# A change to a kernel

A Trainium2 kernel in raw Bass. Each change is traced through the code before it is run; then its result is given, and at the end why.

## The inputs

From the reference program:

~~~python
kernel_name = 'mk_xattn_seq_d4_seqx_r4_0947b1'
~~~

The reference program's inputs, by name, type and shape:

~~~text
x: float32 [4, 512, 256]
ctx_1024: float32 [4, 512, 256]
mask_BxSxS_ik0: int32 [4, 512, 512]
mask_BxSxS2_if1: int32 [4, 512, 512]
mask_BxSxS2_ik0: int32 [4, 512, 512]
L0_xattn_Wq1: float32 [16, 256, 16]
L0_xattn_Wk1: float32 [16, 256, 16]
L0_xattn_Wv1: float32 [16, 256, 16]
L0_xattn_Wq2: float32 [16, 256, 16]
L0_xattn_Wk2: float32 [16, 256, 16]
L0_xattn_Wv2: float32 [16, 256, 16]
L0_xattn_ln1_g: float32 [256]
L0_xattn_ln1_b: float32 [256]
L0_xattn_ln2_g: float32 [256]
L0_xattn_ln2_b: float32 [256]
L0_xattn_ln3_g: float32 [256]
L0_xattn_ln3_b: float32 [256]
L0_xattn_fc1_w: float32 [256, 256]
L0_xattn_fc1_b: float32 [256]
L0_xattn_fc2_w: float32 [256, 256]
L0_xattn_fc2_b: float32 [256]
L1_xattn_norm1_w: float32 [256]
L1_xattn_norm2_w: float32 [256]
L1_xattn_norm3_w: float32 [256]
L1_xattn_sa_wq: float32 [256, 256]
L1_xattn_sa_wk: float32 [256, 256]
L1_xattn_sa_wv: float32 [256, 256]
L1_xattn_sa_wo: float32 [256, 256]
L1_xattn_ca_wq: float32 [256, 256]
L1_xattn_ca_wk: float32 [256, 256]
L1_xattn_ca_wv: float32 [256, 256]
L1_xattn_ca_wo: float32 [256, 256]
L1_xattn_gate_w: float32 [8, 256]
L1_xattn_exp_w1: float32 [8, 1024, 256]
L1_xattn_exp_w2: float32 [8, 256, 1024]
L1_xattn_sh_w1: float32 [1024, 256]
L1_xattn_sh_w2: float32 [256, 1024]
L2_xattn_sa_wq: float32 [256, 256]
L2_xattn_sa_bq: float32 [256]
L2_xattn_sa_wk: float32 [256, 256]
L2_xattn_sa_bk: float32 [256]
L2_xattn_sa_wv: float32 [256, 256]
L2_xattn_sa_bv: float32 [256]
L2_xattn_sa_wo: float32 [256, 256]
L2_xattn_sa_bo: float32 [256]
L2_xattn_ca_wq: float32 [256, 256]
L2_xattn_ca_bq: float32 [256]
L2_xattn_ca_wk: float32 [256, 256]
L2_xattn_ca_bk: float32 [256]
L2_xattn_ca_wv: float32 [256, 256]
L2_xattn_ca_bv: float32 [256]
L2_xattn_ca_wo: float32 [256, 256]
L2_xattn_ca_bo: float32 [256]
L2_xattn_ff_w1: float32 [256, 1024]
L2_xattn_ff_b1: float32 [1024]
L2_xattn_ff_w2: float32 [1024, 256]
L2_xattn_ff_b2: float32 [256]
L2_xattn_ln1_g: float32 [256]
L2_xattn_ln1_b: float32 [256]
L2_xattn_ln2_g: float32 [256]
L2_xattn_ln2_b: float32 [256]
L2_xattn_ln3_g: float32 [256]
L2_xattn_ln3_b: float32 [256]
L3_xattn_Wq: float32 [256, 256]
L3_xattn_bq: float32 [256]
L3_xattn_Wk: float32 [256, 256]
L3_xattn_bk: float32 [256]
L3_xattn_Wv: float32 [256, 256]
L3_xattn_bv: float32 [256]
L3_xattn_gamma: float32 [256]
L3_xattn_beta: float32 [256]
~~~

## The kernel

This version passes the check below. Parts that the changes do not touch are left out, as marked.

~~~python
from contextlib import ExitStack
import concourse.bass as bass
from concourse import mybir
F32 = mybir.dt.float32
F32R = mybir.dt.float32r
BF16 = mybir.dt.bfloat16
I32 = mybir.dt.int32
U32 = mybir.dt.uint32
ALU = mybir.AluOpType
ACT = mybir.ActivationFunctionType
AX = mybir.AxisListType
B, S, D = 4, 512, 256
P = 128
KB = D // P
QT = S // P
NT = B * QT
E, HID = 8, 4 * D
HB = HID // P
SLOTS = 512
G = SLOTS // P
GS = 2 * G
BIG = float(2 ** 66)
WQ, WK, WV, WO, WEND = 0, 256, 512, 768, 1024
SELW = 512 + 64
PARTS = ((0, 0), (1, 0), (0, 1))
ROW_HIGH, ROW_PEN, ROW_LOW = 3, 7, 35
class Stage:
    def __init__(self, name, dk=16, causal=False, mask=None, length=False, kv="self", rms=False,
                 wo=False, bias=False, ln=True, eps=1e-5):
        self.name, self.dk, self.causal, self.mask, self.length = name, dk, causal, mask, length
        self.kv, self.rms, self.wo, self.bias, self.ln, self.eps = kv, rms, wo, bias, ln, eps
        self.heads = D // dk
        self.slot = 2 * dk
        self.per_group = P // self.slot
        self.couples = self.per_group // 2
        self.halves = QT * self.couples
    def width(self, qt):
        return (qt + 1) * P if self.causal else S
    def since(self, kb):
        return kb * P if self.causal else 0
    def place(self, u, x):
        if self.dk == 16:
            return slice(x % 2 * 64, x % 2 * 64 + 64), 2 * u + x // 2
        return slice(0, P), 2 * u + x
ATT = [
    Stage("L0 self", causal=True, length=True),
    Stage("L0 cross", length=True, kv="mctx"),
    Stage("L1 self", mask=0, rms=True, wo=True, ln=False),
    Stage("L1 cross", mask=1, kv="ctx", rms=True, wo=True, ln=False),
    Stage("L2 self", mask=2, wo=True, bias=True),
    Stage("L2 cross", mask=1, kv="ctx", wo=True, bias=True),
    Stage("L3", dk=32, causal=True, kv="ctx", bias=True, eps=1e-6),
]
SL = 2 * P
TILES = (2 * NT * P + E * (SL - 1)) // SL
HALVES = 2 * TILES
class Feed:
    def __init__(self, hb, masked=False):
        self.hb, self.masked = hb, masked
        self.width = hb * P * 2 * KB
        self.chunks = self.width // S
        self.blocks = QT * hb
        self.ahead = 2
FEED = {"f0": Feed(D // P, masked=True), "f2": Feed(HB)}
ORDER = ["a0", "a1", "f0", "a2", "a3", "moe", "a4", "a5", "f2", "a6"]
BLOCKS = [["a0", "a1"], ["f0"], ["a2", "a3"], ["moe"], ["a4", "a5"], ["f2"], ["a6"]]
class Signal:
    def __init__(self, sem, per, unit=1, after=None):
        self.sem, self.per, self.unit, self.base = sem, per, unit, {}
        total = self.start = 1 if unit == 1 else 0
        for st in ORDER:
            self.base[st] = total
            total += (per.get(st, 0) * B + (after or {}).get(st, 0)) * unit
        self.total = total
    def at(self, st, b, k):
        b, off = b if isinstance(b, tuple) else (b, 0)
        per = self.per.get(st, 0) * self.unit
        return b * per + (self.base[st] + off * per + k * self.unit)
class Tally:
    def __init__(self, sem, unit=1):
        self.sem, self.unit, self.count, self.value = sem, unit, 0, {}
    def mark(self, *key):
        self.count += self.unit
        self.value[key] = self.count
    def at(self, *key):
        return self.sem, self.value.get(key, 0)
def times(b, n, more=0):
    b, off = b if isinstance(b, tuple) else (b, 0)
    return b * n + (off * n + more)
def timetable(a):
    h, out = a.halves, []
    step = h // 4
    for qt in range(QT):
        out += [(2 + qt, "on", -1, qt), (3 + qt, "ot", -1, qt), (4 + qt, "y", -1, qt),
                (qt + (5 if a.wo else 3), "ln", -1, qt)]
    for u in range(QT):
        out += [(u * h + 1, "oT", 0, u - 1), (u * h, "stack", 0, u + 3),
                (u * h, "split", 0, u + 1), (u * h + 1, "m", 0, u + 1), (u * h + 1, "mrows", 0, u + 1)]
    out += [(1, "qz", 1, 0), (4, "len", 1, 0), (7, "pen", 1, 0),
            (h + 3, "qz", 1, 1), (h + 6, "len", 1, 1), (h + 7, "pen", 1, 1)]
    out += [(4, "maskld", 1, 0), (7, "maskcv", 1, 0),
            (9, "maskld", 1, 1), (13, "maskcv", 1, 1)]
    out += [(h + 1, "q", 1, 1), (h + 2 * step, "k", 1, 1), (2 * h + 1, "V", 1, 0), (2 * h + 2 * step, "V", 1, 1)]
    out += [(2 * h + n * step, "mT", 1, n) for n in range(QT)]
    out += [(2 * h, "cnld", 2, 0), (2 * h, "tokens", 2, 0), (2 * h + 2 * step, "norms", 2, 0),
            (2 * h + 3 * step, "kvld", 2, 0), (3 * h, "x", 2, 0), (3 * h, "x", 2, 1)]
    out += [(3 * h + step, "c", 2, 0), (3 * h + step, "c", 2, 1), (3 * h + 2 * step, "q", 2, 0),
            (3 * h + 3 * step, "k", 2, 0)]
    out += [(0, "wload", 0, 0), (1, "wscale", 0, 0), (2 * h + 3, "rawload", 0, 0)]
    return out
def wanted(work, a, st, b, first):
    n = int(st[1:])
    return {"ot": a.wo, "y": a.wo, "ln": a.ln, "len": a.length, "qz": a.length, "pen": a.length, "maskld": a.mask is not None,
            "maskcv": a.mask is not None, "mT": a.mask is not None, "cnld": a.kv == "mctx",
            "c": a.kv == "mctx", "kvld": a.kv == "ctx", "tokens": a.rms or a.length, "norms": a.rms,
            "wload": b == 1 and 1 <= n < len(ATT) - 1, "wscale": b == 2 and n < len(ATT) - 1,
            "rawload": b == 2 and first and st != "a6"}.get(work, True)
def schedule(stages, base):
    units = [(st, b) for st in stages for b in range(B)]
    end = base + len(units)
    halves = ATT[int(stages[0][1:])].halves
    couples = halves // QT
    for j in range(4 * base - 6, 4 * end + 2):
        m, u = divmod(j, 4)
        def there(g):
            return base <= g // 4 < end
        beside = {}
        for t, work, ahead, n in timetable(ATT[int(stages[0][1:])]):
            beside.setdefault(t, []).append((work, ahead, n))
        for h in range(halves):
            if there(j):
                yield ("ST", j, h)
            if there(j + 2):
                yield ("S", j + 2, h)
            if there(j):
                yield ("exp", j, h)
            for work, ahead, n in beside.get(u * halves + h, []):
                if work in ("oT", "stack", "split", "m", "mrows"):
                    if there(4 * m + n):
                        yield (work, 4 * m + n, 0)
                    continue
                k = m + ahead
                if base <= k < end:
                    st, b = units[k - base]
                    if wanted(work, ATT[int(st[1:])], st, b, st == stages[0]):
                        yield (work, k, n)
            kb = h // couples - 1
            if h % couples == 0:
                if kb >= 0 and there(j):
                    yield ("PV", j, kb)
                if kb < 0 and there(j - 1):
                    yield ("PV", j - 1, QT - 1)
RINGED = {"x": "AD", "c": "AD", "q": "DD", "k": "DD", "V": "AA", "len": "AA", "m": "AA", "on": "DDDD",
          "ot": "AAAA", "y": "DDDD", "mT": "AAAA"}
def build(nc, io, ctx):
    def sb(name, shape, dt):
        return ctx.enter_context(nc.sbuf_tensor(name, shape, dt))
    def sem(name):
        return ctx.enter_context(nc.semaphore(name))
    def signal(name, unit=1, after=None, **per):
        out = {}
        for key, n in per.items():
            for st in ORDER:
                if st == key or (key == "feed" and st[0] == "f"):
                    out[st] = n(st) if callable(n) else n
        return Signal(sem(name), out, unit, after)
    def tally(name, unit=1):
        return Tally(sem(name), unit)
    att = {f"a{n}": s for n, s in enumerate(ATT)}
    X = sb("X", [P, NT, D], F32)
    wt = sb("wt", [P, 2, KB, WEND], F32)
    wcol = sb("wcol", [P, 2, 6], F32)
    wrow = sb("wrow", [P, 2, 4, D], F32)
    raw = sb("raw", [P, 2 * KB * HID], F32)
    wcolf = sb("wcolf", [P, HB], F32)
    wrowf = sb("wrowf", [P, 3, D], F32)
    y = sb("y", [P, 2, D], F32)
    xh = sb("xh", [P, 2, D], F32)
    junk = sb("junk", [P, D], F32)
    identf = sb("identf", [P, P], F32)
    identb = sb("identb", [P, P], BF16)
    causal = sb("causal", [P, P], BF16)
    gw = sb("gw", [P, KB, E], F32)
    norm3 = sb("norm3", [P, KB], F32)
    iota8 = sb("iota8", [P, E], F32)
    selz = sb("selz", [P, 32], F32)
    epsilon = sb("epsilon", [P, 2], F32)
    eps_of = {eps: epsilon[:, n:n + 1] for n, eps in enumerate((1e-5, 1e-6))}
    minus_half = sb("minus_half", [P, 4], F32)
    keep = sb("keep", [P, 2, NT], F32)
    bn = sb("bn", [P, 2, 6], F32)
    mv = sb("mv", [P, 2, 2], F32)
    ve = sb("ve", [P, 2, 1], F32)
    rstd = sb("rstd", [P, 2, 1], F32)
    ss = sb("ss", [P, QT], F32)
    ms = sb("ms", [P, QT], F32)
    rs4 = sb("rs4", [P, QT], F32)
    SB = [ctx.enter_context(nc.psum_tensor(f"scores{n}", [P, 2, S], F32)) for n in range(2)]
    RB = [ctx.enter_context(nc.psum_tensor(f"ring{n}", [P, S], F32)) for n in range(3)]
    OB = ctx.enter_context(nc.psum_tensor("outputs", [P, S], F32))
    RING = [SB[n // 2][:, n % 2, :] for n in range(4)]
    OUTS = [RB[0], RB[1], OB, RB[2]]
    c_first = sem("c_first")
    c_const = sem("c_const")
    c_x0 = sem("c_x0")
    c_x = sem("c_x")
    c_w = [sem("c_weights0"), sem("c_weights1")]
    c_ready = sem("c_ready")
    c_blank = sem("c_blank")
    c_fixed = sem("c_fixed")
    c_static = sem("c_static")
    c_ring = tally("c_ring")
    c_rA = tally("c_rA")
    c_rD = tally("c_rD")
    c_st = tally("c_st")
    c_exp = tally("c_exp")
    c_pv = tally("c_pv")
    c_oT = tally("c_oT")
    c_hi = tally("c_hi")
    c_split = tally("c_split")
    c_stack = [tally(f"c_stack{n}", 16) for n in range(4)]
    c_mrows = [tally("c_mrows0", 16), tally("c_mrows1", 16)]
    c_keep = tally("c_keep")
    c_squares = tally("c_squares")
    c_sums = tally("c_sums")
    c_normed = tally("c_normed")
    c_cn = tally("c_cn", 16)
    c_cs = tally("c_cs")
    c_kv = tally("c_kv", 16)
    c_mask = tally("c_mask", 16)
    c_maskb = tally("c_maskb")
    c_swap = tally("c_swap", 16)
    c_selz = sem("c_selz")
    c_qz = tally("c_qz")
    c_pen = tally("c_pen")
    c_mean = tally("c_mean")
    c_root = tally("c_root")
    c_centred = tally("c_centred")
    c_done = tally("c_done")
    c_out = tally("c_out", 16)
    c_var = signal("c_var", feed=QT)
    c_rstd = signal("c_rstd", feed=QT)
    c_xh = signal("c_xh", feed=QT)
    c_xout = signal("c_xout", feed=QT)
    def counted(name, f):
        return Signal(sem(name), {}, 1, {st: f(FEED[st]) for st in FEED})
    token_blocks = {st: QT * KB for st in FEED}
    c_raw = sem("c_raw")
    c_rawb = sem("c_rawb")
    c_turned = Signal(sem("c_turned"), {}, 1, token_blocks)
    c_thigh = Signal(sem("c_thigh"), {}, 1, token_blocks)
    c_tlow = Signal(sem("c_tlow"), {}, 1, token_blocks)
    c_whigh = counted("c_whigh", lambda f: f.chunks)
    c_wlow = counted("c_wlow", lambda f: f.chunks)
    c_hid = counted("c_hid", lambda f: f.blocks)
    c_high = counted("c_high", lambda f: f.blocks)
    c_low = counted("c_low", lambda f: f.blocks)
    c_h = counted("c_h", lambda f: NT)
    c_hD = counted("c_hD", lambda f: NT)
    m_zero = sem("m_zero")
    m_cleared = sem("m_cleared")
    m_route = sem("m_route")
    m_square = sem("m_square")
    m_mean = sem("m_mean")
    m_xs = sem("m_xs")
    m_store = sem("m_store")
    m_turned = sem("m_turned")
    m_thigh = sem("m_thigh")
    m_tlow = sem("m_tlow")
    m_gwsplit = sem("m_gwsplit")
    m_logits = sem("m_logits")
    m_gap = sem("m_gap")
    m_gate = sem("m_gate")
    m_mask = sem("m_mask")
    m_rank = sem("m_rank")
    m_tiles = sem("m_tiles")
    m_onehot = sem("m_onehot")
    m_inverse = sem("m_inverse")
    m_index = sem("m_index")
    m_whigh = sem("m_whigh")
    m_wlow = sem("m_wlow")
    m_hid = sem("m_hid")
    m_high = sem("m_high")
    m_low = sem("m_low")
    m_unit = sem("m_unit")
    m_added = sem("m_added")
    m_raw = [sem(f"m_raw{c}") for c in range(4)]
    m_gather = [sem("m_gather0"), sem("m_gather1")]
    m_rows = sem("m_rows")
    m_rowhigh = sem("m_rowhigh")
    m_rowlow = sem("m_rowlow")
    m_out = sem("m_out")
    m_scaled = sem("m_scaled")
    m_scatter = sem("m_scatter")
    m_sum = [sem(f"m_sum{b}") for b in range(B)]
    m_x = sem("m_x")
    spread_rows = nc.dram_tensor("moe_tokens", (NT * P, D), F32).ap()
    total = nc.dram_tensor("moe_total", ((NT + 2) * P, D), F32).ap()
    def tile(b, qt):
        return X[:, bass.ds(times(b, QT, qt), 1), :].rearrange("p o d -> p (o d)")
    x_done = {}
    def wait_x(eng, st, b):
        before = ORDER[ORDER.index(st) - 1]
        if st == "a0":
            eng.wait_ge(*((c_x0, 16) if type(b) is int and b == 0 else (c_x, 16)))
        elif before == "moe":
            eng.wait_ge(m_x, b + 1)
        elif before[0] == "f":
            eng.wait_ge(c_xout.sem, c_xout.at(before, b, QT))
        else:
            eng.wait_ge(*x_done[before, b, QT - 1])
    def wait_weights(eng, n):
        eng.wait_ge(c_w[n % 2], 48 * (n // 2 + 1))
    def deviation(pool, st, b, qt, eps):
        r = qt % 2
        pool.wait_ge(c_var.sem, c_var.at(st, b, qt + 1))
        pool.tensor_tensor(ve[:, r, :], mv[:, r, 1:2], eps_of[eps], ALU.add)
        pool.drain()
        pool.tensor_tensor(rstd[:, r, :], ve[:, r, :], minus_half[:, 0:1], ALU.pow).then_inc(c_rstd.sem, 1)
    def gain(pool, st, b, qt, gamma, beta):
        pool.wait_ge(c_xh.sem, c_xh.at(st, b, qt + 1))
        pool.tensor_tensor(xh[:, qt % 2, :], xh[:, qt % 2, :], gamma, ALU.mult)
        pool.drain()
        pool.tensor_tensor(tile(b, qt), xh[:, qt % 2, :], beta, ALU.add).then_inc(c_xout.sem, 1)
    def moments(dve, st, b, qt):
        r = qt % 2
        dve.drain()
        dve.bn_stats(bn[:, r, :], y[:, r, :])
        dve.drain()
        dve.bn_aggr(mv[:, r, :], bn[:, r, :]).then_inc(c_var.sem, 1)
    def centre(dve, st, b, qt):
        r = qt % 2
        dve.wait_ge(c_rstd.sem, c_rstd.at(st, b, qt + 1))
        dve.wait_ge(c_xout.sem, c_xout.at(st, b, max(qt - 1, 0)))
        dve.tensor_scalar(xh[:, r, :], y[:, r, :], mv[:, r, 0:1], rstd[:, r, :], ALU.subtract,
                          ALU.mult).then_inc(c_xh.sem, 1)
    def load_feed(sp, st):
        if st == "moe":
            sp.dma_start(raw[:, :], io["moew"][E:E + 1, :, :].rearrange("o p n -> (o p) n")).then_inc(c_raw, 16)
            return
        f = FEED[st]
        sp.dma_start(wcolf[:, 0:f.hb], io[f"{st}col"]).then_inc(c_rawb, 16)
        sp.dma_start(wrowf[:, :, :], io[f"{st}row"]).then_inc(c_rawb, 16)
        sp.dma_start(raw[:, 0:f.width], io[f"{st}w"]).then_inc(c_raw, 16)
    def attention_block(mem, stages):
        def sb(name, shape, dt):
            return mem.enter_context(nc.sbuf_tensor(f"{name}_{stages[0]}", shape, dt))
# ... lines 348 to 361 left out
        Q, K = stacks[:, :, 0, :], stacks[:, :, 1, :]
# ... lines 363 to 366 left out
        V = sb("V", [P, 2, QT, SLOTS], F32)
# ... lines 368 to 400 left out
        def bank(*key):
            return RB[ring[key] % 3]
        def stack_transfers():
            return 9 if length else 7
        for kind, j, n in work:
# ... lines 406 to 435 left out
            if kind == "kvld":
                c_kv.mark(j)
            if kind == "maskld":
                c_mask.mark(j, n)
            if kind == "maskcv":
                c_maskb.mark(j, n)
            if kind == "mT" and n == QT - 1:
                for _ in range(2):
                    c_swap.mark(j)
            if kind == "qz":
                c_qz.mark(j, n)
            if kind == "pen":
                c_pen.mark(j, n)
            if kind == "ln":
                c_mean.mark(j, n)
                c_root.mark(j, n)
# ... lines 452 to 454 left out
                if last and n == QT - 1:
                    c_out.mark(j)
            if kind == "y" and not att[units[j][0]].ln:
                x_done[(*units[j], n)] = c_rD.at("y", j, n)
        def scores_bank(j, h):
            return SB[((j - 4 * base) * halves + h) % 2]
        def halves_before(j, h, n):
            return divmod(j * halves + h - n, halves)
        def stage_of(m):
            st, b = units[m]
            return st, b, att[st], int(st[1:]) % 2
        @block.sync
        def _(sp):
            def weights(n):
                k = n % 2
                sp.dma_start(wt[:, k, :, :], io[f"w{n}"]).then_inc(c_w[k], 16)
                sp.dma_start(wcol[:, k, :], io[f"col{n}"]).then_inc(c_w[k], 16)
                sp.dma_start(wrow[:, k, :, :], io[f"row{n}"]).then_inc(c_w[k], 16)
            def same(src, count):
                return src.unsqueeze(1).to_broadcast([src.shape[0], count, src.shape[1]])
# ... lines 475 to 495 left out
            def minimum_rows(j):
                u = j % 4
                done = c_mrows[j % 2].sem
                sp.wait_ge(*c_rA.at("m", j, 0))
                for t in range(2):
                    sp.dma_start(stacks[ROW_HIGH:P:32, 2 * u + t, 0, :].bitcast(F32),
                                 mrow[4 * t:4 * t + 4, j % 2, :].bitcast(F32)).then_inc(done, 16)
# ... lines 503 to 523 left out
            for kind, j, n in work:
# ... lines 525 to 533 left out
                if kind == "cnld":
                    _, b, _, _ = stage_of(j)
                    sp.wait_ge(*c_ring.at("c", j - 1, 1))
                    sp.dma_start(cn[:, :, :], io["ctx"][b:b + 1, :, :]
                                 .rearrange("o (q p) d -> p (o q) d", p=P)).then_inc(c_cn.sem, 16)
                if kind == "maskld":
                    _, b, a, _ = stage_of(j)
                    sp.wait_ge(*c_maskb.at(*((j, 0) if n else (j - 1, 1))))
                    sp.dma_start(maski[:, :, :], io[f"mask{a.mask}"][b:b + 1, n * 2 * P:(n + 1) * 2 * P, :]
                                 .rearrange("o (q p) n -> p (o q) n", p=P)).then_inc(c_mask.sem, 16)
                if kind == "mT" and n == QT - 1:
                    sp.wait_ge(*c_rA.at("mT", j, n))
                    for r in range(2):
                        sp.dma_start(maskS[64 * r:64 * r + 64, j % 2, :, :],
# ... lines 548 to 553 left out
                if kind == "rawload":
                    if first:
                        sp.wait_ge(m_cleared, 32)
                    load_feed(sp, ORDER[ORDER.index(stages[-1]) + 1])
                if kind == "ln" and last and n == QT - 1:
                    _, b, _, _ = stage_of(j)
                    for t in range(QT):
# ... lines 561 to 566 left out
        def _(pool):
            def scale(n):
                a, k = ATT[n], n % 2
                wait_weights(pool, n)
                wq = wt[:, k, :, WQ:WK]
                pool.tensor_scalar(wq, wq, -a.dk ** -0.5, None, ALU.mult)
                pool.tensor_scalar(wcol[:, k, 0:KB], wcol[:, k, 0:KB], -a.dk ** -0.5, None, ALU.mult)
                pool.drain()
                pool.sem_inc(c_ready, 1)
# ... lines 576 to 591 left out
            def first_query(j, blk):
                if j == 0 and blk == 0:
                    pool.wait_ge(c_selz, 1)
                pool.wait_ge(*c_hi.at("q", j, blk))
                pool.wait_ge(*c_rD.at("q", j, blk))
                pool.wait_ge(*c_ring.at("len", j - 1, blk))
                pool.tensor_tensor(qz[:, blk, :, :], parts[:, blk, 1::-1, 0:1].bitcast(F32).to_broadcast([P, 2, 32]),
                                   selz[:, :].unsqueeze(1).to_broadcast([P, 2, 32]), ALU.mult).then_inc(c_qz.sem, 1)
# ... lines 600 to 623 left out
            for kind, j, n in work:
# ... lines 625 to 643 left out
                if kind == "norms":
# ... lines 645 to 648 left out
                    pool.tensor_tensor(xs[:, :, :], X[:, b * QT:(b + 1) * QT, :],
                                       rs4[:, :].unsqueeze(2).to_broadcast([P, QT, D]), ALU.mult)\
                        .then_inc(c_normed.sem, 1)
                if kind == "maskcv":
                    pool.wait_ge(*c_mask.at(j, n))
                    pool.wait_ge(*c_rD.at("S", 4 * (j - 2) + 3, halves - 1, 1))
                    pool.tensor_scalar(maskb[:, j % 2, 2 * n:2 * n + 2, :], maski[:, :, :], 0.0, BIG, ALU.is_equal, ALU.mult)\
                        .then_inc(c_maskb.sem, 1)
                if kind == "ln":
                    st, b, a, k = stage_of(j)
                    r = n % 2
# ... lines 660 to 669 left out
        def _(pe):
            def bank_free(*key):
                n = ring[key]
                if n >= 3:
                    given, before = turns[n - 3]
                    pe.wait_ge(*given.at(*before))
# ... lines 676 to 689 left out
            def key_penalties(j, h):
# ... lines 691 to 694 left out
                if a.mask is not None and u == 0 and h == 0:
                    pe.wait_ge(*c_rA.at("mT", m, QT - 1))
                    pe.wait_ge(*c_swap.at(m))
                for e in range(2):
# ... lines 699 to 747 left out
            for kind, j, n in work:
# ... lines 749 to 797 left out
                if kind == "V":
                    src = xT if a.kv == "self" else kvT
                    for e in range(2):
                        t = 2 * n + e
                        for kb in range(KB):
                            last = pe.matmul(out[:, e * D:(e + 1) * D], src[:, kb, t * P:(t + 1) * P],
                                             wt[:, k, kb, WV:WO], start=(kb == 0), stop=(kb == KB - 1))
                if kind == "mT":
                    if n == 0:
                        pe.wait_ge(*c_maskb.at(j, 1))
# ... lines 808 to 810 left out
                if kind == "len":
# ... lines 812 to 814 left out
                    for part, other in PARTS:
                        last = pe.matmul(out[0:32, :], qz[:, n, part, :], parts[:, n, (high, low)[other]["k"], :],
                                         start=((part, other) == PARTS[0]), stop=((part, other) == PARTS[-1]))
                if kind == "on":
                    pe.wait_ge(*c_oT.at(4 * j + 3))
                    for g in range(G):
                        last = pe.transpose(out[:, g * P:(g + 1) * P], oT[:, g, n * P:(n + 1) * P], identf[:, :])
                if kind == "ot":
                    pe.wait_ge(*c_rD.at("on", j, n))
                    for kb in range(KB):
                        last = pe.transpose(out[:, kb * P:(kb + 1) * P], o[:, n % 2, kb * P:(kb + 1) * P],
                                            identf[:, :])
                if kind == "y":
                    pe.wait_ge(*c_rA.at("ot", j, n))
                    for kb in range(KB):
                        last = pe.matmul(out[:, 0:D], oTn[:, n % 2, kb, :], wt[:, k, kb, WO:WEND],
# ... lines 831 to 833 left out
        def _(act):
# ... lines 835 to 837 left out
            for kind, j, n in work:
# ... lines 839 to 848 left out
                if kind == "oT":
                    m, u = divmod(j, 4)
                    act.wait_ge(*c_pv.at(j, QT - 1))
                    if u == 0:
                        act.wait_ge(*c_ring.at("on", m - 1, QT - 1))
                    act.activation(oT[:, u, :], OB[:, :], ACT.Copy).then_inc(c_oT.sem, 1)
                if kind == "m":
# ... lines 856 to 858 left out
                if kind == "len":
                    act.wait_ge(*c_ring.at("len", j, n))
                    act.wait_ge(*c_pen.at(j - 1, n))
                    act.activation(energy[:, n, :], bank("len", j, n)[0:8, :], ACT.Copy).then_inc(c_rA.sem, 1)
                if kind not in ("x", "c", "q", "k", "V", "mT", "ot"):
                    continue
                st, b, a, k = stage_of(j)
# ... lines 866 to 886 left out
                if kind == "V" and not a.bias:
# ... lines 888 to 890 left out
                    act.activation(V[:, j % 2, 2 * n:2 * n + 2, :].rearrange("p t (h s) -> p t h s", s=slot)
                                   [:, :, :, 0:a.dk],
                                   bank("V", j, n)[:, :].rearrange("p (t h s) -> p t h s", t=2, s=a.dk), ACT.Copy)\
                        .then_inc(c_rA.sem, 1)
                if kind == "mT":
                    act.wait_ge(*c_ring.at("mT", j, n))
                    act.activation(maskT[:, j % 2, n, :], bank("mT", j, n)[:, :], ACT.Copy).then_inc(c_rA.sem, 1)
                if kind == "ot":
                    act.wait_ge(*c_ring.at("ot", j, n))
                    act.wait_ge(*c_ring.at("y", j, n - 2))
                    act.activation(oTn[:, n % 2, :, :].rearrange("p k n -> p (k n)"), bank("ot", j, n)[:, 0:D],
                                   ACT.Copy).then_inc(c_rA.sem, 1)
        @block.vector
        def _(dve):
            def moments_of(j, n):
                r = n % 2
                dve.drain()
                dve.bn_stats(bn[:, r, :], y[:, r, :])
                dve.drain()
                dve.bn_aggr(mv[:, r, :], bn[:, r, :]).then_inc(c_mean.sem, 1)
# ... lines 911 to 919 left out
            for kind, j, n in work:
# ... lines 921 to 937 left out
                if kind == "split":
# ... lines 939 to 943 left out
                    dve.scalar_tensor_tensor(out=mx[:, j % 2, :, 1:8:apart], in0=negm[:, j % 3, :, :], scalar=-1.0,
                                             in1=mx[:, j % 2, :, 0:8:apart].bitcast(F32), op0=ALU.mult,
                                             op1=ALU.subtract).then_inc(c_split.sem, 1)
                if kind not in ("tokens", "norms", "x", "c", "q", "k", "V", "len", "on", "y", "ln"):
                    continue
                st, b, a, k = stage_of(j)
# ... lines 950 to 982 left out
                if kind == "V" and a.bias:
# ... lines 984 to 986 left out
                    dve.tensor_tensor(V[:, j % 2, 2 * n:2 * n + 2, :].rearrange("p t (h s) -> p t h s", s=slot)
# ... lines 988 to 990 left out
                                      .to_broadcast([P, 2, heads, a.dk]), ALU.add).then_inc(c_rD.sem, 1)
                if kind == "on":
                    view = bank("on", j, n)[:, :].rearrange("p (h s) -> p h s", s=slot)
                    dve.wait_ge(*c_ring.at("on", j, n))
                    dve.reciprocal(rinv[:, :, :], view[:, :, a.dk:a.dk + 1])
                    dve.drain()
                    if a.wo:
                        dve.wait_ge(*c_ring.at("ot", j, n - 2))
                    given = o[:, n % 2, :].rearrange("p (h s) -> p h s", s=a.dk)
                    share = rinv[:, :, :].to_broadcast([P, heads, a.dk])
# ... lines 1001 to 1004 left out
                    else:
                        dve.tensor_tensor(given, view[:, :, 0:a.dk], share, ALU.mult).then_inc(c_rD.sem, 1)
                    if not a.wo:
                        dve.drain()
                        dve.tensor_tensor(y[:, n % 2, :], o[:, n % 2, :], tile(b, n), ALU.add)
                        moments_of(j, n)
                if kind == "y":
                    dve.wait_ge(*c_ring.at("y", j, n))
                    out = bank("y", j, n)[:, 0:D]
                    if not a.ln:
                        dve.tensor_tensor(tile(b, n), out, tile(b, n), ALU.add).then_inc(c_rD.sem, 1)
                    else:
# ... lines 1017 to 1019 left out
                        moments_of(j, n)
                if kind == "ln":
                    r = n % 2
                    dve.wait_ge(*c_root.at(j, n))
# ... lines 1024 to 1026 left out
    def feed_block(mem, stages):
        st = stages[0]
        f = FEED[st]
        def sb(name, shape, dt):
            return mem.enter_context(nc.sbuf_tensor(f"{name}_{st}", shape, dt))
# ... lines 1032 to 1036 left out
        def w1(part, kb, n):
            c = kb * f.hb * P + n * P
            return weights[:, part, c:c + P]
        def w2(part, n):
            c = KB * f.hb * P + n * D
            return weights[:, part, c:c + D]
        def chunk(q):
            return slice(q * S, (q + 1) * S)
        landed = 16 if st == "f0" else 48
        @block.gpsimd
        def _(pool):
            pool.wait_ge(c_rawb, 32 if st == "f0" else 64)
            for n in range(NT + 1):
                if n < NT:
                    deviation(pool, st, n // QT, n % QT, 1e-5)
                if n >= 1:
                    gain(pool, st, (n - 1) // QT, (n - 1) % QT, wrowf[:, 1, :], wrowf[:, 2, :])
# ... lines 1054 to 1152 left out
    def routed_block(mem):
        W = 2 * KB * HID
        QW = W // 4
        UNITS = QT * HB
        SHARED = UNITS
        STEPS = SHARED + 4 * TILES
        def sb(name, shape, dt):
            return mem.enter_context(nc.sbuf_tensor(f"{name}_moe", shape, dt))
# ... lines 1161 to 1194 left out
        OHW = 2 * HALVES + P
        GATHERED, SCALED = 2 * QT * D, 3 * QT * D
        def xs(b):
            return area[:, b * QT * D:(b + 1) * QT * D].rearrange("p (q d) -> p q d", q=QT)
        def onehot(k):
            part = area[:, k % 2 * QT * OHW:(k % 2 + 1) * QT * OHW].rearrange("p (t c) -> p t c", t=QT)
            return (part[:, :, 0:HALVES], part[:, :, HALVES:2 * HALVES], part[:, :, 2 * HALVES:OHW],
                    part[:, :, 0:2 * HALVES])
        def gathered(i, j):
            c = GATHERED + (i % 2 * 2 + j) * D
            return area[:, c:c + D]
        def scaled(i, j):
            c = SCALED + (i % 2 * 2 + j) * D
            return area[:, c:c + D]
        def quarter(c):
            return slice(c * QW, (c + 1) * QW)
        def w1(i, part, kb, n):
            c = kb * HID + n * P
            return weights[:, (i + 1) % 2, part, c:c + P]
        def w2(i, part, n):
            c = KB * HID + n * D
            return weights[:, (i + 1) % 2, part, c:c + D]
        def step(s):
            return (-1, s) if s < SHARED else divmod(s - SHARED, 4)
        def unit_out(t):
            return OUTS[t][:, 0:D]
        def tile_out(i, j):
            return OUTS[2 * (i % 2) + j][:, 0:D]
        TURN = RING[3]
# ... lines 1224 to 1226 left out
        RANK_AT, INVERSE_AT, ROWS_AT = 6, 15, 1
# ... lines 1228 to 1264 left out
            def gather(i):
                for j in range(2):
                    pool.indirect_dma_start(
                        out=gathered(i, j), out_offset=None, in_=spread_rows[:, :],
                        in_offset=bass.IndirectOffsetOnAxis(ap=row_from[:, 2 * i + j:2 * i + j + 1], axis=0))\
                        .then_inc(m_gather[i % 2], 16)
            def scatter(i):
                pool.wait_ge(m_scaled, i + 1)
                if i == 0:
                    pool.wait_ge(m_cleared, 32)
                else:
                    pool.wait_ge(m_scatter, 32 * i)
                for j in range(2):
                    pool.indirect_dma_start(
                        out=total[:, :], in_=scaled(i, j), in_offset=None, compute_op=ALU.add,
                        out_offset=bass.IndirectOffsetOnAxis(ap=row_to[:, 2 * i + j:2 * i + j + 1], axis=0))\
                        .then_inc(m_scatter, 16)
# ... lines 1282 to 1293 left out
        def _(pe):
            def logits(b):
                pe.wait_ge(m_tlow, (b + 1) * KB)
                if b == 0:
                    pe.wait_ge(m_gwsplit, 2)
                for t in range(b * QT, (b + 1) * QT):
                    for kb in range(KB):
                        for a in range(2):
                            last = pe.matmul(OB[:, t * 2 * E:(t + 1) * 2 * E], tokens[:, a, kb, t * P:(t + 1) * P],
                                             gwp[:, kb, :, :].rearrange("p a e -> p (a e)"),
                                             start=(kb == 0 and a == 0), stop=(kb == KB - 1 and a == 1))
                if b == B - 1:
                    last.then_inc(m_logits, 1)
            def first_layer(s):
                i, q = step(s)
                bank = RING[s % 3]
                if s == 0:
# ... lines 1311 to 1333 left out
            def second_layer(s):
                i, q = step(s)
                pe.wait_ge(m_low, s + 1)
                if i < 0:
# ... lines 1338 to 1364 left out
            def turn_rows(i):
                pe.wait_ge(m_gather[i % 2], 32 * (i // 2 + 1))
                if i >= 1:
                    pe.wait_ge(m_rowlow, KB * i)
                for kb in range(KB):
                    for j in range(2):
                        last = pe.transpose(TURN[:, kb * SL + j * P:kb * SL + (j + 1) * P],
                                            gathered(i, j)[:, kb * P:(kb + 1) * P], identf[:, :])
                last.then_inc(m_rows, 1)
            def ranks():
                pe.wait_ge(m_mask, 1)
                pe.matmul(rank, ordered, member[:, 2, :, :], start=True, stop=False)
                for n in range(1, NT):
                    pe.matmul(rank[:, n:NT, :], ones, member[:, 2, 0:NT - n, :], start=False, stop=(n == NT - 1))
                pe.matmul(sums, ones, member[:, 2, :, :], start=True, stop=True).then_inc(m_rank, 1)
            def inverses(k):
                pe.wait_ge(m_onehot, k + 1)
                _, _, lane, pair = onehot(k)
                for t in range(QT):
                    last = pe.matmul(inverse, lane[:, t, :], pair[:, t, :],
                                     start=(k == 0 and t == 0), stop=(k == 7 and t == QT - 1))
                last.then_inc(m_inverse, 1)
# ... lines 1387 to 1400 left out
            for s in range(STEPS + 2):
                i, q = step(s)
                if s < STEPS:
                    first_layer(s)
# ... lines 1405 to 1415 left out
            def whigh(i, c):
                if i < 0:
                    act.wait_ge(c_raw, 32)
                else:
                    act.wait_ge(m_raw[c], 16 * (i + 1))
                act.activation(weights[:, (i + 1) % 2, 0, quarter(c)], raw[:, quarter(c)], ACT.Copy)\
                    .then_inc(m_whigh, 1)
            def scale_out(i):
                act.wait_ge(m_out, i + 1)
                if i >= 2:
                    act.wait_ge(m_scatter, 32 * (i - 1))
                for j in range(2):
                    last = act.activation(scaled(i, j), tile_out(i, j), ACT.Identity, bias=0.0,
                                          scale=slot_gate[:, 2 * i + j:2 * i + j + 1])
                last.then_inc(m_scaled, 1)
# ... lines 1431 to 1465 left out
            def wlow(i, c):
                dve.wait_ge(m_whigh, 4 * (i + 1) + c + 1)
                dve.tensor_tensor(weights[:, (i + 1) % 2, 1, quarter(c)], raw[:, quarter(c)],
                                  weights[:, (i + 1) % 2, 0, quarter(c)].bitcast(F32), ALU.subtract)\
                    .then_inc(m_wlow, 1)
            def mean_square(b):
                dve.drain()
                dve.wait_ge(m_square, b + 1)
                dve.tensor_reduce(ss[:, :], xs(b), AX.X, ALU.add)
                dve.drain()
                if b >= 1:
                    dve.wait_ge(m_xs, b)
                dve.tensor_scalar(ms[:, :], ss[:, :], 1.0 / D, 1e-5, ALU.mult, ALU.add).then_inc(m_mean, 1)
            def add(unit):
                for t in range(QT):
                    n = unit * QT + t
                    dve.wait_ge(m_unit, n + 1)
                    dve.tensor_tensor(X[:, n, :], unit_out(t), X[:, n, :], ALU.add).then_inc(m_added, 1)
            def best():
                dve.wait_ge(m_logits, 1)
                both = OB[:, 0:NT * 2 * E].rearrange("p (n a e) -> p n a e", n=NT, a=2)
                dve.tensor_copy(lg[:, :, :], both[:, :, 0, :])
                dve.drain()
                dve.tensor_tensor(lg[:, :, :], lg[:, :, :], both[:, :, 1, :], ALU.add)
                dve.drain()
                for n in range(NT):
                    dve.max(top[:, n, :], lg[:, n, :])
                dve.drain()
                dve.tensor_tensor(gap[:, 0, :], top[:, :, 1], top[:, :, 0], ALU.subtract).then_inc(m_gap, 1)
            def indices(half):
                for n in range(half * NT // 2, (half + 1) * NT // 2):
                    dve.max_index(topi[:, n, :], top[:, n, :], lg[:, n, :])
            def members():
                dve.drain()
                dve.tensor_copy(chosen[:, :, :].rearrange("p c n -> p n c"), topi[:, :, 0:2])
                dve.drain()
                for c in range(2):
                    dve.tensor_tensor(member[:, c, :, :], iota8[:, :].unsqueeze(1).to_broadcast([P, NT, E]),
                                      chosen[:, c, :].unsqueeze(2).to_broadcast([P, NT, E]), ALU.is_equal)
                dve.drain()
                dve.tensor_tensor(member[:, 2, :, :], member[:, 0, :, :], member[:, 1, :, :], ALU.add)\
                    .then_inc(m_mask, 1)
            def gates():
                dve.wait_ge(m_gate, 1)
                dve.tensor_scalar(gate[:, 1, :], gap[:, 1, :], 1.0, None, ALU.add)
                dve.drain()
                dve.reciprocal(gate[:, 0, :], gate[:, 1, :])
                dve.drain()
                dve.tensor_tensor(gate[:, 1, :], gap[:, 1, :], gate[:, 0, :], ALU.mult)
# ... lines 1515 to 1528 left out
            def experts():
                dve.drain()
                dve.tensor_tensor(grid[:, :, :], spans[:, 1, :].unsqueeze(1).to_broadcast([P, TILES, E]),
                                  lanes[:, 0:TILES].unsqueeze(2).to_broadcast([P, TILES, E]), ALU.is_le)
                dve.tensor_tensor(spans[:, 2, :], spans[:, 1, :], spans[:, 0, :], ALU.subtract)
                dve.drain()
                dve.tensor_reduce(expert_f[:, :], grid[:, :, :], AX.X, ALU.add)
                dve.tensor_scalar(spans[:, 2, :], spans[:, 2, :], float(SL), None, ALU.mult)
                dve.drain()
                dve.tensor_copy(expert_i[:, :], expert_f[:, :]).then_inc(m_tiles, 1)
# ... lines 1539 to 1656 left out
def kernel(**inputs):
# ... lines 1658 to 1662 left out
    def rows(w):
        return w.reshape(-1, P, w.shape[-1]).transpose(1, 0, 2)
    def expert(w1, w2):
        return np.concatenate([rows(w1).reshape(P, -1), rows(w2).reshape(P, -1)], 1)
    zero = np.zeros(D, np.float32)
    zeros = np.zeros((D, D), np.float32)
    def heads(w):
        return w.transpose(1, 0, 2).reshape(D, D)
    L0, L1, L2, L3 = "L0_xattn_", "L1_xattn_", "L2_xattn_", "L3_xattn_"
    ws = []
    for n in (1, 2):
        ws.append([heads(v[f"{L0}W{c}{n}"]) for c in "qkv"] + [zeros, zero, zero, zero, zero,
                  v[f"{L0}ln{n}_g"], v[f"{L0}ln{n}_b"], zero])
    for n, p in ((1, "sa"), (2, "ca")):
        ws.append([v[f"{L1}{p}_w{c}"].T for c in "qkvo"] + [zero] * 6 + [v[f"{L1}norm{n}_w"]])
    for n, p in ((1, "sa"), (2, "ca")):
        ws.append([v[f"{L2}{p}_w{c}"] for c in "qkvo"] + [v[f"{L2}{p}_b{c}"] for c in "qkvo"]
                  + [v[f"{L2}ln{n}_g"], v[f"{L2}ln{n}_b"], zero])
    ws.append([v[f"{L3}W{c}"] for c in "qkv"] + [zeros] + [v[f"{L3}b{c}"] for c in "qkv"]
              + [zero, v[f"{L3}gamma"], v[f"{L3}beta"], zero])
    def spread(*vectors):
        return np.broadcast_to(np.stack(vectors)[None], (P, len(vectors), D))
    arrays = {"x": v["x"], "ctx": v["ctx_1024"],
              "ctxT": v["ctx_1024"].transpose(0, 2, 1).reshape(B, KB, P, S).transpose(0, 2, 1, 3),
              "mask0": v["mask_BxSxS_ik0"], "mask1": v["mask_BxSxS2_if1"], "mask2": v["mask_BxSxS2_ik0"]}
    for n, (wq, wk, wv, wo, bq, bk, bv, bo, g, be, nw) in enumerate(ws):
        arrays[f"w{n}"] = rows(np.concatenate([wq, wk, wv, wo], 1))
        arrays[f"col{n}"] = np.concatenate([bq.reshape(KB, P), bk.reshape(KB, P), nw.reshape(KB, P)]).T
        arrays[f"row{n}"] = spread(bv, bo, g, be)
# ... lines 1692 to 1718 left out
    io = {name: nc.dram_tensor(f"in_{name}", a.shape, mybir.dt.from_np(a.dtype), kind="ExternalInput").ap()
          for name, a in arrays.items()}
    io["out"] = nc.dram_tensor("out", (B, S, D), F32, kind="ExternalOutput").ap()
# ... lines 1722 to 1726 left out
~~~

## The check

Each version is built for the chip and then run in the instruction-level simulator with its race detector on. The run must end, and the outputs must be finite and agree with the reference within bounds. A version can fail by a data race, a semaphore race, a deadlock, NaN or inf, wrong values, a read of memory that it has not written, or a refusal by the build. The simulator fills memory that was never written with NaN and refuses most reads of bytes that still belong to an earlier tile. The race detector takes semaphore waits and drains, with what follows from them, as order. Queue order serves between TensorE's matmuls and transposes, except in the row-tile case below; on another engine it does not order a compute instruction's write after an earlier compute instruction's read, whatever the distance. It also counts as data races, when nothing orders them, two engines on one PSUM bank and 32-partition quadrant, reads included; two matmuls from different row tiles of one tiling mode into one bank and quadrant; and two Pool instructions in which different Q7 cores both read or both write the same 16 partitions, the cores being counted from each operand's start partition. A wait on an engine's compute instruction covers its earlier compute instructions. Most reads of SBUF or PSUM bytes last written under another tensor's name are refused, padding included.

## Change 1, to the kernel above

~~~diff
--- before.py
+++ after.py
@@ -91,8 +91,9 @@
     h, out = a.halves, []
     step = h // 4
     for qt in range(QT):
-        out += [(2 + qt, "on", -1, qt), (3 + qt, "ot", -1, qt), (4 + qt, "y", -1, qt),
-                (qt + (5 if a.wo else 3), "ln", -1, qt)]
+        late = 2 * qt
+        out += [(2 + late, "on", -1, qt), (3 + late, "ot", -1, qt), (4 + late, "y", -1, qt),
+                (late + (5 if a.wo else 4), "ln", -1, qt)]
     for u in range(QT):
         out += [(u * h + 1, "oT", 0, u - 1), (u * h, "stack", 0, u + 3),
                 (u * h, "split", 0, u + 1), (u * h + 1, "m", 0, u + 1), (u * h + 1, "mrows", 0, u + 1)]
~~~

### Trace

1. The only hunk is in `timetable`. "on", "ot", "y" and "ln" now step by `2 * qt` instead of `qt`, and "ln" without `wo` starts at 4 instead of 3. Touched: the issue position of that work in every attention block, hence the `c_ring`, `c_rA` and `c_rD` order. The tiles read and written include `oT`, `o`, `oTn`, `y`, `mv`, the `RB` ring and X.

2. New positions, with `ahead` -1: "on" 2,4,6,8; "ot" 3,5,7,9; "y" 4,6,8,10. "ln" is at 5,7,9,11 with `wo` and at 4,6,8,10 without. Before, "on" was 2..5 and the last "ln" was 6 or 8.

3. Stage sizes. For dk=16: slot 32, per_group 4, couples 2, `halves` 8, so 32 positions per unit. For dk=32 (only `a6`): slot 64, per_group 2, couples 1, `halves` 4, so 16 positions per unit with `u * 4 + h`. `a6` is a block of its own, so its timetable uses h=4.

4. h=8: does `y` get overwritten before its reader? Without `wo`, "on" n writes `y[:, n % 2]` at 2+2n. "ln" n-2 reads it at 4+2(n-2)=2n, earlier on the same VectorE stream. With `wo`, "y" n+2 is at 8+2n and "ln" n at 5+2n. This closes on the positions, with the `dve.drain()` ahead of each write of `y`. `mv` and `bn` alternate the same way.

5. h=8: `oT` reuse. ACT for "oT" has `if u == 0: act.wait_ge(*c_ring.at("on", m - 1, QT - 1))`. The entry `(u * h + 1, "oT", 0, u - 1)` with u=1 puts oT(4m) at 9. "on" qt=3 is at 8. At position 8 TensorE needs no work issued behind ACT's position 9: scores work there reuses a bank two halves back, exp of position 6. PV(4m+1, 0) comes at position 10. No cycle shows here.

6. h=8 tail: `range(4 * base - 6, 4 * end + 2)` leaves j=4*end and 4*end+1 after the last unit, positions 0..15. The last "ln" at 11 fits. Next-stage users of X, such as the "x" work at 3h=24 for unit m+2, need unit m-2, which is long finished.

7. h=4 (`a6`): the same `oT` question. oT(4m) is at u*h+1 = 5, but "on"(m-1, 3) is now at 8 (before the change, 5, with the "on" entries listed ahead of "oT"). So ACT at position 5 waits for a `c_ring` value that TensorE posts only at position 8. First trip with both sides: m = base+1, batch 1. The tally is filled from the whole work list before the engine loops, so the key exists and the wait is real rather than 0.

8. Can TensorE reach position 8 while ACT stands at 5? Order per half: ST, S, exp, beside work, PV. ACT has issued exp of position 5 and is stopped, so exp of positions 6 and 7 is behind that wait. `scores_bank` is `SB[(...) % 2]`: the scores of position 8 take the bank that exp of position 6 reads. ST of position 8 is yielded before "on" of position 8. The wait lines of `query_scores` and `key_scores` are left out, but that bank cannot be rewritten without waiting for that exp.

9. A second path gives the same cycle sooner. With couples=1, PV(4m+1, 0) is at j=4m+1, h=1, i.e. position 5. It writes `OB`, which ACT's oT(4m) must still copy: `act.activation(oT[:, u, :], OB[:, :], ...)`. The wait inside `outputs` is left out; the version without it would overwrite unread results. TensorE therefore stands at position 5 for ACT, and ACT stands for TensorE's position 8. Its queue is in order for matmuls, so "on" cannot go ahead.

10. h=4 tail: positions 0..7 exist after the last unit. "on" qt=3 (8) and "ln" qt=2 (8) and qt=3 (10) are never yielded for batch 3 of `a6`. The output DMA hangs on `if kind == "ln" and last and n == QT - 1`, so the rows of batch 3 would never be written. That would leave NaN in the output, but only if the run got to its end.

11. Weighing: the blocks with h=8 show no fault. In `a6`, batch 1, ACT and TensorE wait on each other on every schedule, which comes before the missing tail of batch 3. The forecast is a deadlock; the unwritten output ranks second.

Verdict before the run: it deadlocks (chance of passing: 2 in 100).

### Result

The version deadlocked.

~~~text
DeadlockException: Deadlock detected!
simulate(): machine quiescent with 34 timeline(s) still parked — deadlock:
  core 0 I-32752: parked on SemWait { wait: SyncWait { sync_type: semaphore, id: 111, ant_name: Some("c_rA"), wait_mode: sem_ge_imm, wait_value: Some(310), wait_reg: None }, receive_overhead_ns: 0 }
  core 0 I-32889: parked on SemWait { wait: SyncWait { sync_type: semaphore, id: 140, ant_name: Some("c_centred"), wait_mode: sem_ge_imm, wait_value: Some(66), wait_reg: None }, receive_overhead_ns: 35 }
  core 0 I-33512: parked on SemWait { wait: SyncWait { sync_type: semaphore, id: 116, ant_name: Some("c_oT"), wait_mode: sem_ge_imm, wait_value: Some(101), wait_reg: None }, receive_overhead_ns: 29 }
[cut]
~~~

## Trying a fix

Steps 7 and 9 found this. Ninety-six "oT" marks precede `a6` and its batch 0 adds four, so `c_oT` 101 is batch 1's first, the copy stopped behind "on" 3. `c_centred` 66 is batch 0's second "ln". The stride must follow `halves`, which also restores step 10's tail.

~~~diff
--- before.py
+++ after.py
@@ -92,5 +92,5 @@
     step = h // 4
     for qt in range(QT):
-        late = 2 * qt
+        late = step * qt
         out += [(2 + late, "on", -1, qt), (3 + late, "ot", -1, qt), (4 + late, "y", -1, qt),
                 (late + (5 if a.wo else 4), "ln", -1, qt)]
~~~

`step` is 2 for h=8, so those blocks keep the new spacing. For `a6` it is 1: "on" stands at 2..5, with qt=3 listed ahead of "oT" at 5 and before that position's PV. "ln" stands at 4..7, inside the tail's last position 7, and "ln" n-2 is listed before "on" n. The remaining risk is a wait or a reuse in left-out lines of the h=8 blocks; the failing run reached batch 1 of `a6`, so it is small. Chance of passing: 92 in 100.

The patched version passed the check.

The pass confirms that the patch cures the deadlock in `a6` and leaves no rows of batch 3 unwritten; the patched version was not run on a chip. `a6` gives up the doubled stride and keeps only the "ln" start of 4, while the h=8 blocks keep all of the change. Reading 101 and 66 as `a6` entries rested on left-out `mark` lines, which the try did not say. The printed code shows no other place to mend.

## Why change 1 failed

The deciding rule comes from the code and the message: two in-order streams each wait for a later instruction of the other. Before the change, "on" n = 3 stood at position 5 and was listed ahead of "oT" there, and PV came after both, which protected these lines. A chip would hang too. The Trainium skill, in its pages on hangs and on TensorE, names unsatisfiable semaphore waits as a usual cause of hangs and says that matmuls stay in program order.

The trace in hindsight. Steps 7 and 9 decided it, and both hold. The result bears out the wait in `outputs` that step 9 inferred from left-out lines: something is parked on `c_oT`. Step 8's bank path rests on the left-out scores waits and stays unsettled, but is not needed. Step 10's second fault recounts correctly, though no run showed it alone and its NaN is a guess. The patched version lacks it, with "ln" of `a6` ending at 7, the last position of the tail.

To carry over. When entries of a software-pipelined timetable are moved by fixed offsets, recheck them in every stage, the one with the fewest positions first: in its own engine's stream each producer must come ahead of any instruction that waits for work held up behind that producer's consumer, and it must be issued before the tail ends.
